# Two residual self-attention layers over images, group norm in the first

A Trainium2 kernel in raw Bass, and a series of changes to it. Each change is traced through the code, then its result is given.

`build` runs `LAYERS * IMAGES` turns; each turn has four head pairs, and each pair has 16 slots, one per head and block of 128 query rows. The tensor engine makes scores, transposed probabilities, projections and `pv` products; ACT does exponentials and high-part rounding, DVE maxima, low parts and sums, Pool the scaling of probabilities and further low parts, and SP the DMAs. All small products share two PSUM banks, `ps_m[0]` and `ps_m[1]`, which `group_banks` hands out alternately in the order of `schedule`. One token per bank in `small_free` lets `start_small` take a bank and its last reader return it; counted semaphores such as `to_act`, `hi_out`, `to_dve` and `o_out` order the other steps. float32r operands are kept as a high and a low part, so several matmuls add up to one product.

## The inputs

The reference program's inputs, by name, type and shape:

~~~text
x: float32 [8, 512, 32, 32]
L0_conv_gn_w: float32 [512]
L0_conv_gn_b: float32 [512]
L0_conv_qkv_w: float32 [1536, 512]
L0_conv_qkv_b: float32 [1536]
L0_conv_proj_w: float32 [512, 512]
L0_conv_proj_b: float32 [512]
L1_conv_w_qkv: float32 [512, 1536]
L1_conv_b_qkv: float32 [1536]
L1_conv_w_proj: float32 [512, 512]
L1_conv_b_proj: float32 [512]
~~~

## The kernel

This version passes the check below.

~~~python
from contextlib import ExitStack
import concourse.bass as bass
from concourse import mybir
F32 = mybir.dt.float32
F32R = mybir.dt.float32r
ALU = mybir.AluOpType
ACT = mybir.ActivationFunctionType
AX_X = mybir.AxisListType.X
P = 128
LAYERS = 2
HEADS = 8
BANK = 512
GROUPS = 32
EPS = 1e-6
HI, LO = 0, 1
SLOTS = 16
STATS_SLOTS = (5, 6, 7, 8, 9, 10, 14, 15)
STATS_PAIR = 1
MOMENTS_SLOT = 4
MEAN_SLOT, VAR_SLOT = 6, 14
NORM_PAIR = 2
NORM_SLOT = 6
X_SLOTS = [(2, 10, 0, 0), (2, 11, 0, 1), (2, 12, 0, 2), (2, 14, 0, 3),
           (2, 15, 1, 0), (3, 0, 1, 1), (3, 3, 1, 2), (3, 4, 1, 3)]
K_OUT_SLOT = 11
O_OUT_SLOTS = (1, 9)
ACC_OUT_SLOT = 4
SPLIT_W = {"v": (3, 4), "o": (6, 7), "q": (10, 11), "k": (14, 15)}
def head_of(u):
    return u % 2
def schedule(p):
    between, after = [None] * SLOTS, [None] * SLOTS
    for u in range(SLOTS):
        if u % 4 == 3:
            between[u] = ("pv", 0, u // 4)
        if u % 4 == 0:
            between[u] = ("pv", 1, (u // 4 - 1) % 4)
    after[0], between[1] = ("vt", 0), ("vt", 1)
    for c in range(4):
        after[2 + c] = ("proj", 1, c)
        after[10 + c] = ("proj", 0, c)
    for u, item in {2: ("q", 0), 5: ("v", 0), 6: ("q", 1), 9: ("k", 0), 10: ("k", 1), 14: ("v", 1)}.items():
        between[u] = item
    if p == STATS_PAIR:
        after[MEAN_SLOT], after[VAR_SLOT] = ("mean",), ("var",)
    return between, after
def group_banks():
    order = [(p, *item) for p in range(4) for pair in zip(*schedule(p)) for item in pair if item]
    assert len(order) % 2 == 0
    return {key: n % 2 for n, key in enumerate(order)}
Q_OUT_SLOT = 1 + schedule(0)[0].index(("q", 1))
def build(nc, x, w, b, gn, pb, y):
    IMAGES, C, T = x.shape
    KC = C // P
    PAIRS = HEADS // 2
    D = C // HEADS
    SCALE = float(D) ** -0.5
    HALF = T // 2
    NC8 = T // P
    TURNS = LAYERS * IMAGES
    assert D == 64 and KC == 4 and PAIRS == 4 and HALF == BANK and NC8 * 2 == SLOTS
    with ExitStack() as ctx:
        def sb(name, shape, dt=F32):
            return ctx.enter_context(nc.sbuf_tensor(name, shape, dt))
        def sem(name):
            return ctx.enter_context(nc.semaphore(name))
        xs = sb("xs", [P, 2, KC, T], F32R)
        raw = sb("raw", [P, KC, T])
        acc = sb("acc", [P, KC, T])
        wt = {n: sb(f"w_{n}", [P, 2, KC, P], F32R) for n in "qkvo"}
        stage = sb("w_stage", [P, KC, P])
        nat = sb("nat", [P, 2, T], F32R)
        qst = sb("q_stack", [P, 2, 2, T], F32R)
        khi = sb("k_hi", [P, 2, 2, T], F32R)
        klo = sb("k_lo", [P, 2, 2, T], F32R)
        vt = sb("v_channels", [P, T])
        vst = sb("v_pixels", [P, NC8, 4, D], F32R)
        probs = [sb(f"probs{i}", [P, T]) for i in range(4)]
        pt = [sb(f"probs_t{n}", [P, 2, NC8, 256], F32R) for n in ("hi", "lo")]
        o_half = sb("o_half", [P, 256])
        o_sum = sb("o_sum", [P, BANK])
        o_hi = sb("o_hi", [P, BANK], F32R)
        o_lo = sb("o_lo", [P, BANK], F32R)
        ident = sb("ident", [P, P])
        averager = sb("averager", [P, P])
        bias = sb("bias", [P, LAYERS * PAIRS, 3])
        gnw = sb("gnw", [P, LAYERS, KC])
        gnb = sb("gnb", [P, LAYERS, KC])
        gate = sb("gate", [P, LAYERS, 2])
        oscale = sb("oscale", [P, LAYERS])
        obias = sb("obias", [P, LAYERS, KC])
        stats = sb("stats", [P, KC, 2, 6])
        moments = sb("moments", [P, KC, 2])
        gmean = sb("gmean", [P, KC])
        cvar = sb("cvar", [P, KC])
        rstd = sb("rstd", [P, KC])
        power = sb("power", [P, KC])
        coef_a0 = sb("coef_a0", [P, KC])
        coef_a = sb("coef_a", [P, KC])
        coef_b = sb("coef_b", [P, KC])
        neg_max = sb("neg_max", [P, 2])
        row_sum = sb("row_sum", [P, 2])
        row_inv = sb("row_inv", [P, 4])
        ps_s = [ctx.enter_context(nc.psum_tensor(f"ps_scores{i}", [P, T], F32)) for i in range(2)]
        ps_t = ctx.enter_context(nc.psum_tensor("ps_transposed", [P, T], F32))
        ps_m = [ctx.enter_context(nc.psum_tensor(f"ps_small{i}", [P, BANK], F32)) for i in range(2)]
        scores_ready = sem("scores_ready")
        scores_free = sem("scores_free")
        max_ready = sem("max_ready")
        exp_done = sem("exp_done")
        inv_ready = sem("inv_ready")
        probs_ready = sem("probs_ready")
        t_ready = sem("t_ready")
        t_hi = sem("t_hi")
        t_lo = sem("t_lo")
        small_free = [sem(f"small_free{i}") for i in range(2)]
        to_act = sem("to_act")
        to_dve = sem("to_dve")
        hi_out = sem("hi_out")
        q_out = sem("q_out")
        k_out = sem("k_out")
        q_stacked = sem("q_stacked")
        k_stacked = sem("k_stacked")
        w_first = [sem(f"w_first{i}") for i in range(3)]
        stage_ready = sem("stage_ready")
        stage_used = sem("stage_used")
        wq_hi = sem("wq_hi")
        wq_lo = sem("wq_lo")
        w_hi = sem("w_hi")
        w_ready = {n: sem(f"w_ready_{n}") for n in "qkvo"}
        o_out = sem("o_out")
        o_hi_done = sem("o_hi_done")
        o_split = sem("o_split")
        acc_ready = [sem(f"acc_ready{c}") for c in range(KC)]
        acc_done = sem("acc_done")
        out_ready = sem("out_ready")
        stored = [sem(f"stored{c}") for c in range(KC)]
        raw_first = [sem(f"raw_first{c}") for c in range(KC)]
        raw_ready = sem("raw_ready")
        raw_used = sem("raw_used")
        dve_own = sem("dve_own")
        moments_ready = sem("moments_ready")
        var_ready = sem("var_ready")
        rstd_ready = sem("rstd_ready")
        coef_ready = sem("coef_ready")
        xn_ready = sem("xn_ready")
        x_hi = sem("x_hi")
        x_split = sem("x_split")
        params = sem("params")
        const_ready = sem("const_ready")
        pool_own = sem("pool_own")
        bank = group_banks()
        KINDS = "qkvo"
        def first_w(t, kind):
            at = acc[:, 2, 0:BANK] if kind == "v" else acc[:, t, KINDS.index(kind) * BANK:(KINDS.index(kind) + 1) * BANK]
            return at.rearrange("p (k m) -> p k m", k=KC)
        block = ctx.enter_context(nc.Block())
        @block.sync
        def _(sp):
            for c in range(KC):
                sp.dma_start(raw[:, c, :], x[0, c * P:(c + 1) * P, :]).then_inc(raw_first[c], 16)
            sp.dma_start(acc[:, 0, :], w[0, :, 0:2, :].rearrange("p s n -> p (s n)")).then_inc(w_first[0], 16)
            sp.dma_start(acc[:, 2, 0:BANK], w[0, :, 2, :]).then_inc(w_first[1], 16)
            sp.dma_start(bias[:], b.rearrange("t p j -> p t j")).then_inc(params, 16)
            sp.dma_start(gnw[:, 0, :], gn[0]).then_inc(params, 16)
            sp.dma_start(gnb[:, 0, :], gn[1]).then_inc(params, 16)
            sp.dma_start(obias[:], pb.rearrange("l p c -> p l c")).then_inc(params, 16)
            sp.dma_start(acc[:, 1, :], w[1, :, 0:2, :].rearrange("p s n -> p (s n)")).then_inc(w_first[2], 16)
            sp.dma_start(stage[:].rearrange("p k m -> p (k m)"), w[1, :, 2, :]).then_inc(stage_ready, 16)
            def stack_q(par):
                sp.wait_ge(q_out, 1).then_inc(q_out, -1)
                for h in range(2):
                    for part in (HI, LO):
                        sp.dma_start(qst[part * D:part * D + D, par, h, :].bitcast(F32), nat[h * D:h * D + D, part, :].bitcast(F32)).then_inc(q_stacked, 16)
            def stack_k(par):
                sp.wait_ge(k_out, 1).then_inc(k_out, -1)
                for h in range(2):
                    for dst, part in ((khi, HI), (klo, LO)):
                        for up in range(2):
                            sp.dma_start(dst[up * D:up * D + D, par, h, :].bitcast(F32), nat[h * D:h * D + D, part, :].bitcast(F32)).then_inc(k_stacked, 16)
            def stage_w(kind, t):
                sp.wait_ge(stage_used, 1).then_inc(stage_used, -1)
                sp.dma_start(stage[:].rearrange("p k m -> p (k m)"),
                             w[bass.ds(t, 1), :, KINDS.index(kind), :].rearrange("o p n -> (o p) n")).then_inc(stage_ready, 16)
            def store(c, at):
                sp.wait_ge(out_ready, 1).then_inc(out_ready, -1)
                sp.dma_start(y[bass.ds(at, 1), c * P:(c + 1) * P, :].rearrange("o p t -> (o p) t"), acc[:, c, :]).then_inc(stored[c], 16)
            def is_stored(c):
                sp.wait_ge(stored[c], 16).then_inc(stored[c], -16)
            def turn(i, layer, source, this, following, next_one):
                layer_next = (i + 1) // IMAGES % LAYERS
                for p in range(PAIRS):
                    g2 = layer * PAIRS + p + 2 if p < 2 else layer_next * PAIRS + p - 2
                    if p == 0:
                        sp.wait_ge(raw_used, 2 * KC).then_inc(raw_used, -2 * KC)
                        sp.dma_start(raw[:], following[bass.ds(next_one, 1)].rearrange("o (c p) t -> p (o c) t", p=P)).then_inc(raw_ready, 16)
                    stage_w("o", layer * PAIRS + p)
                    if p == 0:
                        store(0, i)
                    stack_q((p + 1) % 2)
                    if p == 0:
                        for c in range(1, KC):
                            store(c, i)
                            is_stored(c - 1)
                            sp.dma_start(acc[:, c - 1, :], source[bass.ds(this, 1), (c - 1) * P:c * P, :].rearrange("o p t -> (o p) t")).then_inc(acc_ready[c - 1], 16)
                    stage_w("q", g2)
                    if p == 0:
                        is_stored(KC - 1)
                        sp.dma_start(acc[:, KC - 1, :], source[bass.ds(this, 1), (KC - 1) * P:C, :].rearrange("o p t -> (o p) t")).then_inc(acc_ready[KC - 1], 16)
                    stack_k((p + 1) % 2)
                    stage_w("k", g2)
                    stage_w("v", g2)
            stack_q(0)
            stack_k(0)
            with sp.Fori(0, IMAGES - 1) as i:
                turn(i, 0, x, i, x, i + 1)
            with sp.Fori(IMAGES - 1, IMAGES) as i:
                turn(i, 0, x, i, y, i - IMAGES + 2)
            with sp.Fori(IMAGES, TURNS) as i:
                turn(i, 1, y, i - IMAGES + 1, y, (i + 1) % IMAGES + 1)
            for c in range(KC):
                store(c, TURNS)
            for c in range(KC):
                is_stored(c)
            sp.wait_ge(stage_ready, 16)
        @block.tensor
        def _(pe):
            taken_by = [None, None]
            def start_small(key):
                n = bank[key]
                pe.wait_ge(small_free[n], 1).then_inc(small_free[n], -1)
                taken_by[n] = key
                return ps_m[n]
            def project_in(kind, key, half):
                if half == 0:
                    pe.wait_ge(w_ready[kind], 1).then_inc(w_ready[kind], -1)
                out = start_small(key)
                cols = slice(half * HALF, (half + 1) * HALF)
                terms = [(wl, xl, k) for k in range(KC) for wl, xl in ((HI, HI), (HI, LO), (LO, HI))]
                for n, (wl, xl, k) in enumerate(terms):
                    last = nc.tensor.matmul(out[:], wt[kind][:, wl, k, :], xs[:, xl, k, cols], start=n == 0, stop=n == len(terms) - 1)
                last.then_inc(to_act, 1)
            def scores(u, par):
                pe.wait_ge(scores_free, 1).then_inc(scores_free, -1)
                h, qb = head_of(u), u // 2
                for half in range(2):
                    cols = slice(half * HALF, (half + 1) * HALF)
                    for n, k in enumerate((khi, klo)):
                        last = nc.tensor.matmul(ps_s[u % 2][:, cols], qst[:, par, h, qb * P:(qb + 1) * P], k[:, par, h, cols], start=n == 0, stop=n == 1)
                last.then_inc(scores_ready, 1)
            def transposes(u):
                pe.wait_ge(probs_ready, 1).then_inc(probs_ready, -1)
                for s in range(2):
                    pe.wait_ge(t_lo, 1).then_inc(t_lo, -1)
                    for c in range(4 * s, 4 * s + 4):
                        last = nc.tensor.transpose(ps_t[:, c * P:(c + 1) * P], probs[u % 4][:, c * P:(c + 1) * P], ident[:])
                    last.then_inc(t_ready, 1)
            def attend(key, h):
                out = start_small(key)
                for c in range(NC8):
                    for part in (HI, LO):
                        last = nc.tensor.matmul(out[:, 0:256], vst[:, c, 2 * h:2 * h + 2, :].rearrange("p a d -> p (a d)"), pt[part][:, h, c, :],
                                                start=c == 0 and part == HI, stop=c == NC8 - 1 and part == LO)
                last.then_inc(to_act, 1)
            def turn_v(key, half):
                out = start_small(key)
                for c in range(4):
                    last = nc.tensor.transpose(out[:, c * P:(c + 1) * P], vt[:, (4 * half + c) * P:(4 * half + c + 1) * P], ident[:])
                last.then_inc(to_act, 1)
            def project_out(key, c):
                out = start_small(key)
                for n, (wl, o) in enumerate(((HI, o_hi), (HI, o_lo), (LO, o_hi))):
                    last = nc.tensor.matmul(out[:], wt["o"][:, wl, c, :], o[:], start=n == 0, stop=n == 2)
                last.then_inc(to_dve, 1)
            def group_mean(key):
                pe.wait_ge(moments_ready, 1).then_inc(moments_ready, -1)
                out = start_small(key)
                nc.tensor.matmul(out[:, 0:2 * KC], averager[:], moments[:].rearrange("p c s -> p (c s)"), start=True, stop=True).then_inc(to_dve, 1)
            def group_var(key):
                pe.wait_ge(moments_ready, 1).then_inc(moments_ready, -1)
                out = start_small(key)
                nc.tensor.matmul(out[:, 0:KC], averager[:], cvar[:], start=True, stop=True).then_inc(to_dve, 1)
            def read_out(key):
                if taken_by[bank[key]] == key:
                    pe.wait_ge(small_free[bank[key]], 1)
            def run(key):
                kind = key[1]
                if kind == "pv":
                    attend(key, key[2])
                elif kind == "vt":
                    turn_v(key, key[2])
                elif kind == "proj":
                    if key[2:] == (0, 0):
                        pe.wait_ge(w_ready["o"], 1).then_inc(w_ready["o"], -1)
                    if key[3] == 0:
                        pe.wait_ge(o_split, 1).then_inc(o_split, -1)
                    project_out(key, key[3])
                elif kind in "qkv":
                    project_in(kind, key, key[2])
                elif kind == "mean":
                    group_mean(key)
                elif kind == "var":
                    group_var(key)
            pe.wait_ge(const_ready, 3)
            group_mean((STATS_PAIR, "mean"))
            group_var((STATS_PAIR, "var"))
            for kind, out in (("q", q_out), ("k", k_out), ("v", None)):
                for half in range(2):
                    if kind == "q":
                        pe.wait_ge(x_split, KC).then_inc(x_split, -KC)
                    run((3, kind, half))
                if out is not None:
                    read_out((3, kind, 1))
                    pe.sem_inc(out, 1)
            pe.wait_ge(k_stacked, 128).then_inc(k_stacked, -128)
            for u in range(3):
                scores(u, 0)
            with pe.Fori(0, TURNS):
                for p in range(PAIRS):
                    par = p % 2
                    for u, (between, after) in enumerate(zip(*schedule(p))):
                        transposes(u)
                        if p == 0 and ACC_OUT_SLOT <= u < ACC_OUT_SLOT + KC:
                            read_out((p, "proj", 1, u - ACC_OUT_SLOT))
                            pe.sem_inc(acc_done, 1)
                        if p == PAIRS - 1 and between in (("q", 0), ("q", 1)):
                            pe.wait_ge(x_split, KC).then_inc(x_split, -KC)
                        if between:
                            run((p, *between))
                        if u in O_OUT_SLOTS:
                            read_out((p, "pv", 1, 3 if u == O_OUT_SLOTS[0] else 1))
                            pe.sem_inc(o_out, 1)
                        if u == Q_OUT_SLOT:
                            read_out((p, "q", 1))
                            pe.sem_inc(q_out, 1)
                        if u == K_OUT_SLOT:
                            read_out((p, "k", 1))
                            pe.sem_inc(k_out, 1)
                        if u + 3 == SLOTS:
                            pe.wait_ge(k_stacked, 128).then_inc(k_stacked, -128)
                        scores((u + 3) % SLOTS, par if u + 3 < SLOTS else 1 - par)
                        if after:
                            run((p, *after))
            pe.wait_ge(t_lo, 2).then_inc(t_lo, -2)
            run((0, "pv", 1, 3))
            read_out((0, "pv", 1, 3))
            pe.sem_inc(o_out, 1)
            for c in range(KC):
                run((0, "proj", 1, c))
            read_out((0, "proj", 1, 2))
            read_out((0, "proj", 1, 3))
            pe.sem_inc(acc_done, KC)
        @block.scalar
        def _(act):
            def exps(u):
                act.wait_ge(max_ready, 1).then_inc(max_ready, -1)
                nc.scalar.activation(probs[u % 4][:], ps_s[u % 2][:], ACT.Exp, bias=neg_max[:, u % 2:u % 2 + 1],
                                     accum_out=row_sum[:, u % 2:u % 2 + 1]).then_inc(exp_done, 1)
            def round_qk(p, name, half, bias_ap):
                act.wait_ge(to_act, 1).then_inc(to_act, -1)
                nc.scalar.activation(nat[:, HI, half * HALF:(half + 1) * HALF], ps_m[bank[(p, name, half)]][:], ACT.Identity, bias=bias_ap).then_inc(hi_out, 1)
            def round_v(p, half):
                act.wait_ge(to_act, 1).then_inc(to_act, -1)
                nc.scalar.activation(vst[:, 4 * half:4 * half + 4, 0:4:3, :], ps_m[bank[(p, "vt", half)]][:].rearrange("p (c h d) -> p c h d", c=4, h=2), ACT.Copy).then_inc(hi_out, 1)
            def finish(c, at):
                act.wait_ge(acc_done, 1).then_inc(acc_done, -1)
                nc.scalar.activation(acc[:, c, :], acc[:, c, :], ACT.Identity, bias=obias[:, bass.ds(at, 1), c:c + 1].rearrange("p o c -> p (o c)"),
                                     scale=oscale[:, bass.ds(at, 1)]).then_inc(out_ready, 1)
            def round_t(u):
                h, q = head_of(u), u // 2 % 2 * P
                for s in range(2):
                    act.wait_ge(t_ready, 1).then_inc(t_ready, -1)
                    nc.scalar.activation(pt[HI][:, h, 4 * s:4 * s + 4, q:q + P], ps_t[:, s * BANK:(s + 1) * BANK].rearrange("p (c q) -> p c q", q=P), ACT.Copy).then_inc(t_hi, 1)
            def run(p, item, bias_of):
                if item is None:
                    return
                kind, *where = item
                if kind == "pv":
                    far_half(p, *where)
                elif kind == "vt":
                    round_v(p, where[0])
                elif kind in ("q", "k"):
                    if (kind, *where) == ("k", 0):
                        act.wait_ge(q_stacked, 64).then_inc(q_stacked, -64)
                    round_qk(p, kind, where[0], bias_of("qk".index(kind)))
                elif kind == "v":
                    add_bias_v(p, where[0], bias_of(2))
            def add_bias_v(p, half, bias_ap):
                act.wait_ge(to_act, 1).then_inc(to_act, -1)
                n = bank[(p, "v", half)]
                nc.scalar.activation(vt[:, half * HALF:(half + 1) * HALF], ps_m[n][:], ACT.Identity, bias=bias_ap).then_inc(small_free[n], 1)
            def far_half(p, h, qt):
                act.wait_ge(to_act, 1).then_inc(to_act, -1)
                nc.scalar.activation(o_half[h * D:(h + 1) * D, :], ps_m[bank[(p, "pv", h, qt)]][(1 - h) * D:(2 - h) * D, 0:256], ACT.Copy).then_inc(hi_out, 1)
            def normalise(c):
                nc.scalar.activation(raw[:, c, :], raw[:, c, :], ACT.Identity, bias=coef_b[:, c:c + 1], scale=coef_a[:, c:c + 1]).then_inc(xn_ready, 1)
            def round_w(kind, source):
                nc.scalar.activation(wt[kind][:, HI], source, ACT.Copy, scale=SCALE if kind == "q" else 1.0).then_inc(wq_hi if kind == "q" else w_hi, 1)
            def round_staged(kind):
                act.wait_ge(stage_ready, 16).then_inc(stage_ready, -16)
                round_w(kind, stage[:])
            def round_o():
                act.wait_ge(o_out, 1).then_inc(o_out, -1)
                nc.scalar.activation(o_hi[:], o_sum[:], ACT.Copy).then_inc(o_hi_done, 1)
            act.wait_ge(w_first[0], 16)
            round_w("q", first_w(0, "q"))
            round_w("k", first_w(0, "k"))
            act.wait_ge(w_first[1], 16)
            round_w("v", first_w(0, "v"))
            act.wait_ge(coef_ready, 1).then_inc(coef_ready, -1)
            for c in range(KC):
                normalise(c)
            for kind in "qkv":
                for half in range(2):
                    run(3, (kind, half), lambda j: bias[:, 0, j:j + 1])
                if kind == "q":
                    act.wait_ge(w_first[2], 16)
                if kind != "v":
                    round_w(kind, first_w(1, kind))
            exps(0)
            exps(1)
            with act.Fori(0, TURNS) as i:
                layer = i // IMAGES
                layer_next = (i + 1) // IMAGES % LAYERS
                layer_last = (i + TURNS - 1) // IMAGES % LAYERS
                for p in range(PAIRS):
                    pair = layer * PAIRS + p + 1 if p < 3 else layer_next * PAIRS
                    def bias_of(j):
                        return bias[:, bass.ds(pair, 1), j:j + 1].rearrange("p o j -> p (o j)")
                    after_last = None
                    for u, (between, after) in enumerate(zip(*schedule(p))):
                        if u - 1 in O_OUT_SLOTS:
                            round_o()
                        run(p, after_last, bias_of)
                        round_t(u)
                        exps((u + 2) % SLOTS)
                        run(p, between, bias_of)
                        after_last = after
                        if p == 0 and ACC_OUT_SLOT <= u < ACC_OUT_SLOT + KC:
                            finish(u - ACC_OUT_SLOT, layer_last)
                        for kind, (hi_slot, _) in SPLIT_W.items():
                            if u == hi_slot:
                                round_staged(kind)
                        if p == NORM_PAIR and NORM_SLOT <= u < NORM_SLOT + KC:
                            if u == NORM_SLOT:
                                act.wait_ge(coef_ready, 1).then_inc(coef_ready, -1)
                            normalise(u - NORM_SLOT)
            far_half(0, 1, 3)
            round_o()
            for c in range(KC):
                finish(c, LAYERS - 1)
        @block.vector
        def _(dve):
            def own(instruction):
                instruction.then_inc(dve_own, 1)
                dve.wait_ge(dve_own, 1).then_inc(dve_own, -1)
            def maxima(u):
                dve.wait_ge(scores_ready, 1).then_inc(scores_ready, -1)
                nc.vector.tensor_reduce(neg_max[:, u % 2:u % 2 + 1], ps_s[u % 2][:], AX_X, ALU.max, negate=True).then_inc(max_ready, 1)
            def inverse(u):
                dve.wait_ge(exp_done, 1).then_inc(exp_done, -1)
                dve.sem_inc(scores_free, 1)
                nc.vector.reciprocal(row_inv[:, u % 4:u % 4 + 1], row_sum[:, u % 2:u % 2 + 1]).then_inc(inv_ready, 1)
            def rest_qk(p, name, half, bias_ap):
                dve.wait_ge(hi_out, 1).then_inc(hi_out, -1)
                n = bank[(p, name, half)]
                cols = slice(half * HALF, (half + 1) * HALF)
                nc.vector.scalar_tensor_tensor(out=nat[:, LO, cols], in0=ps_m[n][:], scalar=bias_ap, in1=nat[:, HI, cols].bitcast(F32),
                                               op0=ALU.add, op1=ALU.subtract).then_inc(small_free[n], 1)
            def sum_halves(p, h, qt):
                dve.wait_ge(hi_out, 1).then_inc(hi_out, -1)
                n = bank[(p, "pv", h, qt)]
                rows = slice(h * D, (h + 1) * D)
                nc.vector.tensor_tensor(o_sum[rows, (qt % 2) * 256:(qt % 2 + 1) * 256], ps_m[n][rows, 0:256], o_half[rows, :], ALU.add).then_inc(small_free[n], 1)
            def add_projection(p, half, c):
                dve.wait_ge(to_dve, 1).then_inc(to_dve, -1)
                n = bank[(p, "proj", half, c)]
                cols = slice(half * HALF, (half + 1) * HALF)
                nc.vector.tensor_tensor(acc[:, c, cols], ps_m[n][:], acc[:, c, cols], ALU.add).then_inc(small_free[n], 1)
            def channel_stats(n):
                c, half = n // 2, n % 2
                nc.vector.bn_stats(stats[:, c, half, :], raw[:, c, half * HALF:(half + 1) * HALF]).then_inc(dve_own, 1)
            def channel_moments():
                dve.wait_ge(dve_own, 2 * KC).then_inc(dve_own, -2 * KC)
                for c in range(KC):
                    last = nc.vector.bn_aggr(moments[:, c, :], stats[:, c])
                last.then_inc(moments_ready, 1)
            def last_step():
                dve.wait_ge(dve_own, 1).then_inc(dve_own, -1)
            def group_mean():
                dve.wait_ge(to_dve, 1).then_inc(to_dve, -1)
                n = bank[(STATS_PAIR, "mean")]
                own(nc.vector.tensor_copy(gmean[:], ps_m[n][:, 0:2 * KC].rearrange("p (c s) -> p c s", s=2)[:, :, 0]))
                dve.sem_inc(small_free[n], 1)
            def deviation():
                nc.vector.tensor_tensor(cvar[:], moments[:, :, 0], gmean[:], ALU.subtract).then_inc(dve_own, 1)
            def deviation_squared():
                last_step()
                nc.vector.tensor_tensor(cvar[:], cvar[:], cvar[:], ALU.mult).then_inc(dve_own, 1)
            def channel_variance():
                last_step()
                nc.vector.tensor_tensor(cvar[:], cvar[:], moments[:, :, 1], ALU.add).then_inc(moments_ready, 1)
            def group_variance():
                dve.wait_ge(to_dve, 1).then_inc(to_dve, -1)
                n = bank[(STATS_PAIR, "var")]
                own(nc.vector.tensor_scalar(rstd[:], ps_m[n][:, 0:KC], EPS, None, ALU.add))
                dve.sem_inc(small_free[n], 1)
                dve.sem_inc(var_ready, 1)
            def coef_1(at):
                dve.wait_ge(rstd_ready, 1).then_inc(rstd_ready, -1)
                nc.vector.tensor_tensor(coef_a0[:], rstd[:], gnw[:, bass.ds(at, 1), :].rearrange("p o c -> p (o c)"), ALU.mult).then_inc(dve_own, 1)
            def coef_2(at):
                last_step()
                nc.vector.tensor_tensor(coef_b[:], gmean[:], coef_a0[:], ALU.mult).then_inc(dve_own, 1)
            def coef_3(at):
                last_step()
                nc.vector.tensor_tensor(coef_b[:], gnb[:, bass.ds(at, 1), :].rearrange("p o c -> p (o c)"), coef_b[:], ALU.subtract).then_inc(dve_own, 1)
            def coef_4(at):
                last_step()
                nc.vector.tensor_scalar(coef_b[:], coef_b[:], gate[:, bass.ds(at, 1), 0:1].rearrange("p o c -> p (o c)"), None, ALU.mult).then_inc(dve_own, 1)
            def coef_5(at):
                last_step()
                nc.vector.tensor_scalar(coef_a[:], coef_a0[:], gate[:, bass.ds(at, 1), 0:1].rearrange("p o c -> p (o c)"),
                                        gate[:, bass.ds(at, 1), 1:2].rearrange("p o c -> p (o c)"), ALU.mult, ALU.add).then_inc(coef_ready, 1)
            def round_x(half, c):
                cols = slice(half * HALF, (half + 1) * HALF)
                nc.vector.tensor_copy(xs[:, HI, c, cols], raw[:, c, cols]).then_inc(x_hi, 1)
            def rest_wq(source):
                dve.wait_ge(wq_hi, 1).then_inc(wq_hi, -1)
                nc.vector.scalar_tensor_tensor(out=wt["q"][:, LO], in0=source, scalar=SCALE, in1=wt["q"][:, HI].bitcast(F32),
                                               op0=ALU.mult, op1=ALU.subtract).then_inc(wq_lo, 1)
            def pass_wq():
                dve.wait_ge(wq_lo, 1).then_inc(wq_lo, -1)
                dve.sem_inc(w_ready["q"], 1)
            def rest_v(p, half):
                dve.wait_ge(hi_out, 1).then_inc(hi_out, -1)
                n = bank[(p, "vt", half)]
                nc.vector.tensor_tensor(vst[:, 4 * half:4 * half + 4, 1:3, :], ps_m[n][:].rearrange("p (c h d) -> p c h d", c=4, h=2),
                                        vst[:, 4 * half:4 * half + 4, 0:4:3, :].bitcast(F32), ALU.subtract).then_inc(small_free[n], 1)
            def rest_t(u):
                h, q = head_of(u), u // 2 % 2 * P
                for s in range(2):
                    dve.wait_ge(t_hi, 1).then_inc(t_hi, -1)
                    nc.vector.tensor_tensor(pt[LO][:, h, 4 * s:4 * s + 4, q:q + P], ps_t[:, s * BANK:(s + 1) * BANK].rearrange("p (c q) -> p c q", q=P),
                                            pt[HI][:, h, 4 * s:4 * s + 4, q:q + P].bitcast(F32), ALU.subtract).then_inc(t_lo, 1)
            def run(p, item, bias_of):
                if item is None:
                    return
                kind, *where = item
                if kind == "pv":
                    sum_halves(p, *where)
                elif kind == "vt":
                    rest_v(p, where[0])
                elif kind in ("q", "k"):
                    rest_qk(p, kind, where[0], bias_of("qk".index(kind)))
                elif kind == "proj":
                    half, c = where
                    if p == 0 and half == 0:
                        dve.wait_ge(acc_ready[c], 16).then_inc(acc_ready[c], -16)
                    add_projection(p, half, c)
            nc.vector.memset(vst[:].rearrange("p c a d -> p (c a d)").bitcast(F32), 0.0)
            nc.vector.memset(acc[:, 2, BANK:], 0.0)
            nc.vector.memset(acc[:, 3, :], 0.0)
            nc.vector.memset(o_sum[:], 0.0)
            nc.vector.memset(gate[:, 0, 0:1], 1.0)
            nc.vector.memset(gate[:, 0, 1:2], 0.0)
            nc.vector.memset(gate[:, 1, 0:1], 0.0)
            nc.vector.memset(gate[:, 1, 1:2], 1.0)
            nc.vector.memset(gnw[:, 1, :], 0.0)
            nc.vector.memset(gnb[:, 1, :], 0.0)
            nc.vector.memset(oscale[:, 0:1], 2.0 ** -0.5)
            own(nc.vector.memset(oscale[:, 1:2], 1.0))
            dve.wait_ge(params, 64)
            own(nc.vector.tensor_scalar(bias[:, :, 0], bias[:, :, 0], SCALE, None, ALU.mult))
            own(nc.vector.tensor_scalar(obias[:, 0, :], obias[:, 0, :], oscale[:, 0:1], None, ALU.mult))
            for n in range(2):
                dve.sem_inc(small_free[n], 1)
            dve.sem_inc(scores_free, 2)
            dve.sem_inc(t_lo, 2)
            rest_wq(first_w(0, "q"))
            pass_wq()
            for c in range(KC):
                dve.wait_ge(raw_first[c], 16)
                channel_stats(2 * c)
                channel_stats(2 * c + 1)
            channel_moments()
            group_mean()
            deviation()
            deviation_squared()
            channel_variance()
            group_variance()
            for step in (coef_1, coef_2, coef_3, coef_4, coef_5):
                step(0)
            dve.wait_ge(xn_ready, KC).then_inc(xn_ready, -KC)
            for half in range(2):
                for c in range(KC):
                    round_x(half, c)
            for kind in "qk":
                for half in range(2):
                    run(3, (kind, half), lambda j: bias[:, 0, j:j + 1])
                if kind == "q":
                    rest_wq(first_w(1, "q"))
                    pass_wq()
            maxima(0)
            maxima(1)
            inverse(0)
            inverse(1)
            with dve.Fori(0, TURNS) as i:
                layer = i // IMAGES
                layer_next = (i + 1) // IMAGES % LAYERS
                for p in range(PAIRS):
                    pair = layer * PAIRS + p + 1 if p < 3 else layer_next * PAIRS
                    def bias_of(j):
                        return bias[:, bass.ds(pair, 1), j:j + 1].rearrange("p o j -> p (o j)")
                    after_last = None
                    for u, (between, after) in enumerate(zip(*schedule(p))):
                        if p == STATS_PAIR and u == MEAN_SLOT + 1:
                            group_mean()
                        if p == STATS_PAIR and u == VAR_SLOT + 1:
                            group_variance()
                        maxima((u + 2) % SLOTS)
                        rest_t(u)
                        run(p, after_last, bias_of)
                        inverse((u + 2) % SLOTS)
                        run(p, between, bias_of)
                        after_last = after
                        if u == SPLIT_W["q"][1]:
                            rest_wq(stage[:])
                        if u == SPLIT_W["q"][1] + 1:
                            pass_wq()
                            dve.sem_inc(stage_used, 1)
                        if p == 0 and u in STATS_SLOTS:
                            if u == STATS_SLOTS[0]:
                                dve.wait_ge(raw_ready, 16).then_inc(raw_ready, -16)
                            channel_stats(STATS_SLOTS.index(u))
                        if p == STATS_PAIR and u == MOMENTS_SLOT:
                            channel_moments()
                        if p == STATS_PAIR and MEAN_SLOT + 1 < u <= MEAN_SLOT + 4:
                            (deviation, deviation_squared, channel_variance)[u - MEAN_SLOT - 2]()
                        if p == NORM_PAIR and 0 < u < NORM_SLOT:
                            (coef_1, coef_2, coef_3, coef_4, coef_5)[u - 1](layer_next)
                        for *at, half, c in X_SLOTS:
                            if at == [p, u]:
                                if half == 0:
                                    dve.wait_ge(xn_ready, 1).then_inc(xn_ready, -1)
                                round_x(half, c)
            sum_halves(0, 1, 3)
            for c in range(KC):
                add_projection(0, 1, c)
        @block.gpsimd
        def _(pool):
            def own(instruction):
                instruction.then_inc(pool_own, 1)
                pool.wait_ge(pool_own, 1).then_inc(pool_own, -1)
            def scale_probs(u):
                pool.wait_ge(inv_ready, 1).then_inc(inv_ready, -1)
                nc.gpsimd.tensor_tensor(probs[u % 4][:], probs[u % 4][:], row_inv[:, u % 4:u % 4 + 1].to_broadcast([P, T]), ALU.mult).then_inc(probs_ready, 1)
            def rest_o():
                pool.wait_ge(o_hi_done, 1).then_inc(o_hi_done, -1)
                nc.gpsimd.tensor_tensor(o_lo[:], o_sum[:], o_hi[:].bitcast(F32), ALU.subtract).then_inc(o_split, 1)
            def rest_x(half, c):
                pool.wait_ge(x_hi, 1).then_inc(x_hi, -1)
                cols = slice(half * HALF, (half + 1) * HALF)
                own(nc.gpsimd.tensor_tensor(xs[:, LO, c, cols], raw[:, c, cols], xs[:, HI, c, cols].bitcast(F32), ALU.subtract))
                pool.sem_inc(x_split, 1)
                pool.sem_inc(raw_used, 1)
            def rest_w(kind, source):
                pool.wait_ge(w_hi, 1).then_inc(w_hi, -1)
                own(nc.gpsimd.tensor_tensor(wt[kind][:, LO], source, wt[kind][:, HI].bitcast(F32), ALU.subtract))
                pool.sem_inc(w_ready[kind], 1)
            def inverse_root():
                pool.wait_ge(var_ready, 1).then_inc(var_ready, -1)
                nc.gpsimd.tensor_tensor(rstd[:], rstd[:], power[:], ALU.pow).then_inc(rstd_ready, 1)
            own(nc.gpsimd.memset(ident[:], 0.0))
            nc.gpsimd.affine_select(out=ident[:], in_=ident[:], compare_op=ALU.not_equal, fill=1.0, base=0,
                                    pattern=[[-1, P]], channel_multiplier=1).then_inc(const_ready, 1)
            per_group = C // GROUPS
            own(nc.gpsimd.memset(averager[:], 1.0 / per_group))
            by_group = averager[:].rearrange("p (g m) -> p g m", m=per_group)
            own(nc.gpsimd.affine_select(out=by_group, in_=by_group, compare_op=ALU.is_ge, fill=0.0, base=0,
                                        pattern=[[-per_group, P // per_group], [0, per_group]], channel_multiplier=1))
            nc.gpsimd.affine_select(out=by_group, in_=by_group, compare_op=ALU.is_ge, fill=0.0, base=per_group - 1,
                                    pattern=[[per_group, P // per_group], [0, per_group]], channel_multiplier=-1).then_inc(const_ready, 1)
            nc.gpsimd.memset(power[:], -0.5)
            nc.gpsimd.memset(wt["o"][:].rearrange("p a k m -> p (a k m)").bitcast(F32), 0.0)
            nc.gpsimd.memset(pt[HI][:, 1].rearrange("p c q -> p (c q)").bitcast(F32), 0.0)
            own(nc.gpsimd.memset(pt[LO][:, 1].rearrange("p c q -> p (c q)").bitcast(F32), 0.0))
            pool.sem_inc(const_ready, 1)
            for kind in "kv":
                rest_w(kind, first_w(0, kind))
            inverse_root()
            for half in range(2):
                for c in range(KC):
                    rest_x(half, c)
            rest_w("k", first_w(1, "k"))
            scale_probs(0)
            scale_probs(1)
            with pool.Fori(0, TURNS):
                for p in range(PAIRS):
                    for u in range(SLOTS):
                        if u - 1 in O_OUT_SLOTS:
                            rest_o()
                        for kind in "kvo":
                            if u == SPLIT_W[kind][1]:
                                rest_w(kind, stage[:])
                                pool.sem_inc(stage_used, 1)
                        for n in range(len(X_SLOTS)):
                            x_pair, x_slot, half, c = X_SLOTS[n]
                            if (p, u) == (x_pair + (x_slot + 1) // SLOTS, (x_slot + 1) % SLOTS):
                                rest_x(half, c)
                        scale_probs((u + 2) % SLOTS)
                        if p == NORM_PAIR and u == 0:
                            inverse_root()
            rest_o()
def kernel(x, L0_conv_gn_w, L0_conv_gn_b, L0_conv_qkv_w, L0_conv_qkv_b, L0_conv_proj_w, L0_conv_proj_b,
           L1_conv_w_qkv, L1_conv_b_qkv, L1_conv_w_proj, L1_conv_b_proj):
    import numpy as np
    import concourse.bacc as bacc
    from concourse.bass_utils import run_bass_kernel_spmd
    B, C, H, W = x.shape
    pairs, d = HEADS // 2, C // HEADS
    def lay_in(w_in, w_out):
        q = np.asarray(w_in).reshape(C // P, P, pairs, 2, 3, d).transpose(2, 1, 4, 0, 3, 5).reshape(pairs, P, 3, C)
        o = np.asarray(w_out).reshape(pairs, P, 1, C)
        return np.concatenate([q, o], 2)
    def lay_bias(v):
        return np.asarray(v).reshape(pairs, 2, 3, d).transpose(0, 1, 3, 2).reshape(pairs, P, 3)
    def lay_channels(v):
        return np.asarray(v).reshape(C // P, P).T
    arrays = {
        "x": np.asarray(x).reshape(B, C, H * W),
        "w": np.concatenate([lay_in(np.asarray(L0_conv_qkv_w).T, np.asarray(L0_conv_proj_w).T), lay_in(L1_conv_w_qkv, L1_conv_w_proj)]),
        "b": np.concatenate([lay_bias(L0_conv_qkv_b), lay_bias(L1_conv_b_qkv)]),
        "gn": np.stack([lay_channels(L0_conv_gn_w), lay_channels(L0_conv_gn_b)]),
        "pb": np.stack([lay_channels(L0_conv_proj_b), lay_channels(L1_conv_b_proj)]),
    }
    arrays = {k: np.ascontiguousarray(a) for k, a in arrays.items()}
    nc = bacc.Bacc("TRN2", target_bir_lowering=False, num_devices=1)
    aps = [nc.dram_tensor(n, a.shape, mybir.dt.from_np(a.dtype), kind="ExternalInput").ap() for n, a in arrays.items()]
    y = nc.dram_tensor("y", (2 * B + 1, C, H * W), F32, kind="ExternalOutput").ap()
    build(nc, *aps, y)
    r = run_bass_kernel_spmd(nc, [arrays], core_ids=[0])
    return r.results[0]["y"][B + 1:].reshape(B, C, H, W)
~~~

## The check

Each version is built for the chip and then run in the instruction-level simulator with its race detector on. The run must end, and the outputs must be finite and agree with the reference within bounds. A version can fail by a data race (a PSUM bank conflict among them), a semaphore race, a deadlock, NaN or inf, wrong values, a read of memory that it has not written, or a refusal by the build. The simulator fills memory that was never written with NaN and refuses most reads of bytes that still belong to an earlier tile.

## Change 1, to the kernel above

~~~diff
--- before.py
+++ after.py
@@ -225,11 +225,9 @@
             sp.wait_ge(stage_ready, 16)
         @block.tensor
         def _(pe):
-            taken_by = [None, None]
             def start_small(key):
                 n = bank[key]
                 pe.wait_ge(small_free[n], 1).then_inc(small_free[n], -1)
-                taken_by[n] = key
                 return ps_m[n]
             def project_in(kind, key, half):
                 if half == 0:
@@ -281,8 +279,7 @@
                 out = start_small(key)
                 nc.tensor.matmul(out[:, 0:KC], averager[:], cvar[:], start=True, stop=True).then_inc(to_dve, 1)
             def read_out(key):
-                if taken_by[bank[key]] == key:
-                    pe.wait_ge(small_free[bank[key]], 1)
+                pe.wait_ge(small_free[bank[key]], 1)
             def run(key):
                 kind = key[1]
                 if kind == "pv":
@@ -320,22 +317,24 @@
                     par = p % 2
                     for u, (between, after) in enumerate(zip(*schedule(p))):
                         transposes(u)
+                        if u == Q_OUT_SLOT:
+                            read_out((p, "q", 1))
+                            pe.sem_inc(q_out, 1)
+                        if u == K_OUT_SLOT:
+                            read_out((p, "k", 1))
+                            pe.sem_inc(k_out, 1)
                         if p == 0 and ACC_OUT_SLOT <= u < ACC_OUT_SLOT + KC:
-                            read_out((p, "proj", 1, u - ACC_OUT_SLOT))
+                            if u == ACC_OUT_SLOT + KC - 1:
+                                read_out((p, "proj", 1, KC - 1))
                             pe.sem_inc(acc_done, 1)
                         if p == PAIRS - 1 and between in (("q", 0), ("q", 1)):
                             pe.wait_ge(x_split, KC).then_inc(x_split, -KC)
                         if between:
                             run((p, *between))
                         if u in O_OUT_SLOTS:
-                            read_out((p, "pv", 1, 3 if u == O_OUT_SLOTS[0] else 1))
+                            if u == O_OUT_SLOTS[1]:
+                                read_out((p, "pv", 1, 1))
                             pe.sem_inc(o_out, 1)
-                        if u == Q_OUT_SLOT:
-                            read_out((p, "q", 1))
-                            pe.sem_inc(q_out, 1)
-                        if u == K_OUT_SLOT:
-                            read_out((p, "k", 1))
-                            pe.sem_inc(k_out, 1)
                         if u + 3 == SLOTS:
                             pe.wait_ge(k_stacked, 128).then_inc(k_stacked, -128)
                         scores((u + 3) % SLOTS, par if u + 3 < SLOTS else 1 - par)
@@ -619,8 +618,8 @@
                         if p == STATS_PAIR and u == VAR_SLOT + 1:
                             group_variance()
                         maxima((u + 2) % SLOTS)
+                        run(p, after_last, bias_of)
                         rest_t(u)
-                        run(p, after_last, bias_of)
                         inverse((u + 2) % SLOTS)
                         run(p, between, bias_of)
                         after_last = after
~~~

The change drops `taken_by`, makes `read_out` always wait, moves the `q_out` and `k_out` steps earlier, omits some `read_out` calls, and runs `after_last` before `rest_t` on the vector engine. Two things are to be checked: whether each `q_out`, `k_out`, `o_out` and `acc_done` follows the last read of its PSUM bank, and whether the new vector order meets every `hi_out` and `t_hi` wait.

`q1` holds bank 1 from slot 6, and the next item takes bank 0, so slot 7's `read_out` waits for `rest_qk`. `k1` and its successor `proj(0,0)` use opposite banks, so slot 11's wait, ahead of `pv(0,2)`, is for `k1`. `pv(1,1)` and `k0` differ too, which covers the second `o_out`. Before the first, `vt1` takes bank 0, and its `start_small` waits until `pv(1,3)` is read. In pair 0 `proj(1,0)` to `proj(1,3)` all use bank 0: the `acc_done` steps of slots 4 to 6 follow the successor's `start_small`, and slot 7 waits for the fourth ahead of `pv(0,1)`. Every signal follows its last read.

ACT's order in a slot is `after_last`, `round_t(u)`, `exps`, `between`; DVE's is now `after_last`, `rest_t(u)`, `inverse`, `between`. `hi_out` is raised and taken in one order, and `t_hi` twice on each side. The `after_last` item was issued in tensor slot u-1, before `transposes(u)`, and needs no `rest_t(u)`; the `t_lo` from `rest_t(u)` serves `transposes(u+1)`. No wait closes a circle.

Verdict: it passes the check.

Result: the version passed the check.

## Change 2, on top of change 1

~~~diff
--- before.py
+++ after.py
@@ -14,10 +14,8 @@
 EPS = 1e-6
 HI, LO = 0, 1
 SLOTS = 16
-STATS_SLOTS = (5, 6, 7, 8, 9, 10, 14, 15)
 STATS_PAIR = 1
-MOMENTS_SLOT = 4
-MEAN_SLOT, VAR_SLOT = 6, 14
+MEAN_SLOT, VAR_SLOT = 9, 15
 NORM_PAIR = 2
 NORM_SLOT = 6
 X_SLOTS = [(2, 10, 0, 0), (2, 11, 0, 1), (2, 12, 0, 2), (2, 14, 0, 3),
@@ -38,8 +36,8 @@
     after[0], between[1] = ("vt", 0), ("vt", 1)
     for c in range(4):
         after[2 + c] = ("proj", 1, c)
-        after[10 + c] = ("proj", 0, c)
-    for u, item in {2: ("q", 0), 5: ("v", 0), 6: ("q", 1), 9: ("k", 0), 10: ("k", 1), 14: ("v", 1)}.items():
+        after[11 + c] = ("proj", 0, c)
+    for u, item in {2: ("q", 0), 5: ("q", 1), 6: ("v", 0), 9: ("k", 0), 10: ("k", 1), 14: ("v", 1)}.items():
         between[u] = item
     if p == STATS_PAIR:
         after[MEAN_SLOT], after[VAR_SLOT] = ("mean",), ("var",)
@@ -323,6 +321,9 @@
                         if u == K_OUT_SLOT:
                             read_out((p, "k", 1))
                             pe.sem_inc(k_out, 1)
+                        if u in O_OUT_SLOTS:
+                            read_out((p, "pv", 1, 3 if u == O_OUT_SLOTS[0] else 1))
+                            pe.sem_inc(o_out, 1)
                         if p == 0 and ACC_OUT_SLOT <= u < ACC_OUT_SLOT + KC:
                             if u == ACC_OUT_SLOT + KC - 1:
                                 read_out((p, "proj", 1, KC - 1))
@@ -331,10 +332,6 @@
                             pe.wait_ge(x_split, KC).then_inc(x_split, -KC)
                         if between:
                             run((p, *between))
-                        if u in O_OUT_SLOTS:
-                            if u == O_OUT_SLOTS[1]:
-                                read_out((p, "pv", 1, 1))
-                            pe.sem_inc(o_out, 1)
                         if u + 3 == SLOTS:
                             pe.wait_ge(k_stacked, 128).then_inc(k_stacked, -128)
                         scores((u + 3) % SLOTS, par if u + 3 < SLOTS else 1 - par)
@@ -428,11 +425,11 @@
                         return bias[:, bass.ds(pair, 1), j:j + 1].rearrange("p o j -> p (o j)")
                     after_last = None
                     for u, (between, after) in enumerate(zip(*schedule(p))):
-                        if u - 1 in O_OUT_SLOTS:
-                            round_o()
                         run(p, after_last, bias_of)
                         round_t(u)
                         exps((u + 2) % SLOTS)
+                        if u in O_OUT_SLOTS:
+                            round_o()
                         run(p, between, bias_of)
                         after_last = after
                         if p == 0 and ACC_OUT_SLOT <= u < ACC_OUT_SLOT + KC:
@@ -502,11 +499,10 @@
             def group_variance():
                 dve.wait_ge(to_dve, 1).then_inc(to_dve, -1)
                 n = bank[(STATS_PAIR, "var")]
-                own(nc.vector.tensor_scalar(rstd[:], ps_m[n][:, 0:KC], EPS, None, ALU.add))
-                dve.sem_inc(small_free[n], 1)
-                dve.sem_inc(var_ready, 1)
+                nc.vector.tensor_scalar(rstd[:], ps_m[n][:, 0:KC], EPS, None, ALU.add).then_inc(var_ready, 1)
             def coef_1(at):
                 dve.wait_ge(rstd_ready, 1).then_inc(rstd_ready, -1)
+                dve.sem_inc(small_free[bank[(STATS_PAIR, "var")]], 1)
                 nc.vector.tensor_tensor(coef_a0[:], rstd[:], gnw[:, bass.ds(at, 1), :].rearrange("p o c -> p (o c)"), ALU.mult).then_inc(dve_own, 1)
             def coef_2(at):
                 last_step()
@@ -613,10 +609,6 @@
                         return bias[:, bass.ds(pair, 1), j:j + 1].rearrange("p o j -> p (o j)")
                     after_last = None
                     for u, (between, after) in enumerate(zip(*schedule(p))):
-                        if p == STATS_PAIR and u == MEAN_SLOT + 1:
-                            group_mean()
-                        if p == STATS_PAIR and u == VAR_SLOT + 1:
-                            group_variance()
                         maxima((u + 2) % SLOTS)
                         run(p, after_last, bias_of)
                         rest_t(u)
@@ -628,14 +620,16 @@
                         if u == SPLIT_W["q"][1] + 1:
                             pass_wq()
                             dve.sem_inc(stage_used, 1)
-                        if p == 0 and u in STATS_SLOTS:
-                            if u == STATS_SLOTS[0]:
+                        if p == STATS_PAIR and u < 2 * KC:
+                            if u == 0:
                                 dve.wait_ge(raw_ready, 16).then_inc(raw_ready, -16)
-                            channel_stats(STATS_SLOTS.index(u))
-                        if p == STATS_PAIR and u == MOMENTS_SLOT:
+                            channel_stats(u)
+                        if p == STATS_PAIR and u == 2 * KC:
                             channel_moments()
-                        if p == STATS_PAIR and MEAN_SLOT + 1 < u <= MEAN_SLOT + 4:
-                            (deviation, deviation_squared, channel_variance)[u - MEAN_SLOT - 2]()
+                        if p == STATS_PAIR and MEAN_SLOT < u <= MEAN_SLOT + 4:
+                            (group_mean, deviation, deviation_squared, channel_variance)[u - MEAN_SLOT - 1]()
+                        if p == NORM_PAIR and u == 0:
+                            group_variance()
                         if p == NORM_PAIR and 0 < u < NORM_SLOT:
                             (coef_1, coef_2, coef_3, coef_4, coef_5)[u - 1](layer_next)
                         for *at, half, c in X_SLOTS:
@@ -697,19 +691,18 @@
             with pool.Fori(0, TURNS):
                 for p in range(PAIRS):
                     for u in range(SLOTS):
-                        if u - 1 in O_OUT_SLOTS:
+                        scale_probs((u + 2) % SLOTS)
+                        if u in O_OUT_SLOTS:
                             rest_o()
                         for kind in "kvo":
                             if u == SPLIT_W[kind][1]:
                                 rest_w(kind, stage[:])
                                 pool.sem_inc(stage_used, 1)
-                        for n in range(len(X_SLOTS)):
-                            x_pair, x_slot, half, c = X_SLOTS[n]
-                            if (p, u) == (x_pair + (x_slot + 1) // SLOTS, (x_slot + 1) % SLOTS):
-                                rest_x(half, c)
-                        scale_probs((u + 2) % SLOTS)
                         if p == NORM_PAIR and u == 0:
                             inverse_root()
+                        for *at, half, c in X_SLOTS:
+                            if at == [p, u]:
+                                rest_x(half, c)
             rest_o()
 def kernel(x, L0_conv_gn_w, L0_conv_gn_b, L0_conv_qkv_w, L0_conv_qkv_b, L0_conv_proj_w, L0_conv_proj_b,
            L1_conv_w_qkv, L1_conv_b_qkv, L1_conv_w_proj, L1_conv_b_proj):
~~~

The change reschedules projections, q/v halves and statistics, moves `round_o`, `rest_o` and `rest_x` to other slots, and returns the variance bank's `small_free` in `coef_1`. Two things are to be checked: whether `o_hi` and `o_lo` stay unchanged until every `project_out` reading them ends, and whether that `small_free` increment is reached without the vector engine first waiting on work that needs the bank.

`proj(1,3)` reads `o_hi` and `o_lo` on bank 0, which `pv(0,1)` retakes in slot 7, before the `o_out` of slot 9. `proj(0,3)`, in slot 14, has its bank retaken by the next pair's `pv(1,3)`, or by `var` in pair 1, before the next `o_out`. Both buffers hold. `rest_o`, however, also reads `o_sum`. In pair 0, `between[11]` is `pv(0,2)` on bank 0, whose `sum_halves` overwrites rows 0-63, columns 0-255 of `o_sum`. The tensor engine first waits on this `o_split` for `proj(0,0)`, now in `after[11]`, behind `pv(0,2)`. `transposes(11)` needs `scale_probs(11)`, which Pool issues just ahead of slot 9's `rest_o`; `scale_probs(12)`, behind it, is needed in slot 12. Nothing orders the overwrite after Pool's read, so `o_sum` races.

`var` holds bank 1. In pair 2 `vt0` needs bank 1, ACT's `round_v` waits for `vt0`, and DVE's `rest_v` in slot 1 waits for `round_v`, ahead of `coef_1`, which alone returns the bank. That circle is a deadlock, but it lies two pairs later than the race.

Verdict: it fails with a data race.

Result: the version failed with a data race.

~~~text
RaceCondition: Single-core race (core 0)
WRITE(o_sum) without proper synchronization with prior op READ(o_sum) which is Pool instruction #42, but this WRITE is only synchronized with Pool instructions through #41.
Prior Instruction I-4695 :  PL TensorTensor out=[dt.float32r@o_lo_set:[[512, 128], [1, 512]]] in=[dt.float32@o_sum_set:[[512, 128], [1, 512]], dt.float32@o_hi_set:[[512, 128], [1, 512]]] op=AluOpType.subtract  update:S[o_split]++1
Current Instruction I-3818 : DVE TensorTensor out=[dt.float32@o_sum_set:[[512, 64], [1, 256]]] in=[dt.float32@ps_small0_set:[[512, 64], [1, 256]], dt.float32@o_half_set:[[256, 64], [1, 256]]] op=AluOpType.add  update:S[small_free0]++1
~~~

## Change 3, on top of change 1

~~~diff
--- before.py
+++ after.py
@@ -14,10 +14,8 @@
 EPS = 1e-6
 HI, LO = 0, 1
 SLOTS = 16
-STATS_SLOTS = (5, 6, 7, 8, 9, 10, 14, 15)
 STATS_PAIR = 1
-MOMENTS_SLOT = 4
-MEAN_SLOT, VAR_SLOT = 6, 14
+MEAN_SLOT, VAR_SLOT = 9, 15
 NORM_PAIR = 2
 NORM_SLOT = 6
 X_SLOTS = [(2, 10, 0, 0), (2, 11, 0, 1), (2, 12, 0, 2), (2, 14, 0, 3),
@@ -39,7 +37,7 @@
     for c in range(4):
         after[2 + c] = ("proj", 1, c)
         after[10 + c] = ("proj", 0, c)
-    for u, item in {2: ("q", 0), 5: ("v", 0), 6: ("q", 1), 9: ("k", 0), 10: ("k", 1), 14: ("v", 1)}.items():
+    for u, item in {2: ("q", 0), 5: ("q", 1), 6: ("v", 0), 9: ("k", 0), 10: ("k", 1), 14: ("v", 1)}.items():
         between[u] = item
     if p == STATS_PAIR:
         after[MEAN_SLOT], after[VAR_SLOT] = ("mean",), ("var",)
@@ -323,6 +321,9 @@
                         if u == K_OUT_SLOT:
                             read_out((p, "k", 1))
                             pe.sem_inc(k_out, 1)
+                        if u in O_OUT_SLOTS:
+                            read_out((p, "pv", 1, 3 if u == O_OUT_SLOTS[0] else 1))
+                            pe.sem_inc(o_out, 1)
                         if p == 0 and ACC_OUT_SLOT <= u < ACC_OUT_SLOT + KC:
                             if u == ACC_OUT_SLOT + KC - 1:
                                 read_out((p, "proj", 1, KC - 1))
@@ -331,10 +332,6 @@
                             pe.wait_ge(x_split, KC).then_inc(x_split, -KC)
                         if between:
                             run((p, *between))
-                        if u in O_OUT_SLOTS:
-                            if u == O_OUT_SLOTS[1]:
-                                read_out((p, "pv", 1, 1))
-                            pe.sem_inc(o_out, 1)
                         if u + 3 == SLOTS:
                             pe.wait_ge(k_stacked, 128).then_inc(k_stacked, -128)
                         scores((u + 3) % SLOTS, par if u + 3 < SLOTS else 1 - par)
@@ -428,11 +425,11 @@
                         return bias[:, bass.ds(pair, 1), j:j + 1].rearrange("p o j -> p (o j)")
                     after_last = None
                     for u, (between, after) in enumerate(zip(*schedule(p))):
-                        if u - 1 in O_OUT_SLOTS:
-                            round_o()
                         run(p, after_last, bias_of)
                         round_t(u)
                         exps((u + 2) % SLOTS)
+                        if u in O_OUT_SLOTS:
+                            round_o()
                         run(p, between, bias_of)
                         after_last = after
                         if p == 0 and ACC_OUT_SLOT <= u < ACC_OUT_SLOT + KC:
@@ -613,10 +610,6 @@
                         return bias[:, bass.ds(pair, 1), j:j + 1].rearrange("p o j -> p (o j)")
                     after_last = None
                     for u, (between, after) in enumerate(zip(*schedule(p))):
-                        if p == STATS_PAIR and u == MEAN_SLOT + 1:
-                            group_mean()
-                        if p == STATS_PAIR and u == VAR_SLOT + 1:
-                            group_variance()
                         maxima((u + 2) % SLOTS)
                         run(p, after_last, bias_of)
                         rest_t(u)
@@ -628,14 +621,16 @@
                         if u == SPLIT_W["q"][1] + 1:
                             pass_wq()
                             dve.sem_inc(stage_used, 1)
-                        if p == 0 and u in STATS_SLOTS:
-                            if u == STATS_SLOTS[0]:
+                        if p == STATS_PAIR and u < 2 * KC:
+                            if u == 0:
                                 dve.wait_ge(raw_ready, 16).then_inc(raw_ready, -16)
-                            channel_stats(STATS_SLOTS.index(u))
-                        if p == STATS_PAIR and u == MOMENTS_SLOT:
+                            channel_stats(u)
+                        if p == STATS_PAIR and u == 2 * KC:
                             channel_moments()
-                        if p == STATS_PAIR and MEAN_SLOT + 1 < u <= MEAN_SLOT + 4:
-                            (deviation, deviation_squared, channel_variance)[u - MEAN_SLOT - 2]()
+                        if p == STATS_PAIR and MEAN_SLOT < u <= MEAN_SLOT + 4:
+                            (group_mean, deviation, deviation_squared, channel_variance)[u - MEAN_SLOT - 1]()
+                        if p == NORM_PAIR and u == 0:
+                            group_variance()
                         if p == NORM_PAIR and 0 < u < NORM_SLOT:
                             (coef_1, coef_2, coef_3, coef_4, coef_5)[u - 1](layer_next)
                         for *at, half, c in X_SLOTS:
@@ -681,7 +676,6 @@
             nc.gpsimd.affine_select(out=by_group, in_=by_group, compare_op=ALU.is_ge, fill=0.0, base=per_group - 1,
                                     pattern=[[per_group, P // per_group], [0, per_group]], channel_multiplier=-1).then_inc(const_ready, 1)
             nc.gpsimd.memset(power[:], -0.5)
-            nc.gpsimd.memset(wt["o"][:].rearrange("p a k m -> p (a k m)").bitcast(F32), 0.0)
             nc.gpsimd.memset(pt[HI][:, 1].rearrange("p c q -> p (c q)").bitcast(F32), 0.0)
             own(nc.gpsimd.memset(pt[LO][:, 1].rearrange("p c q -> p (c q)").bitcast(F32), 0.0))
             pool.sem_inc(const_ready, 1)
@@ -697,19 +691,18 @@
             with pool.Fori(0, TURNS):
                 for p in range(PAIRS):
                     for u in range(SLOTS):
-                        if u - 1 in O_OUT_SLOTS:
+                        scale_probs((u + 2) % SLOTS)
+                        if u in O_OUT_SLOTS:
                             rest_o()
                         for kind in "kvo":
                             if u == SPLIT_W[kind][1]:
                                 rest_w(kind, stage[:])
                                 pool.sem_inc(stage_used, 1)
-                        for n in range(len(X_SLOTS)):
-                            x_pair, x_slot, half, c = X_SLOTS[n]
-                            if (p, u) == (x_pair + (x_slot + 1) // SLOTS, (x_slot + 1) % SLOTS):
-                                rest_x(half, c)
-                        scale_probs((u + 2) % SLOTS)
                         if p == NORM_PAIR and u == 0:
                             inverse_root()
+                        for *at, half, c in X_SLOTS:
+                            if at == [p, u]:
+                                rest_x(half, c)
             rest_o()
 def kernel(x, L0_conv_gn_w, L0_conv_gn_b, L0_conv_qkv_w, L0_conv_qkv_b, L0_conv_proj_w, L0_conv_proj_b,
            L1_conv_w_qkv, L1_conv_b_qkv, L1_conv_w_proj, L1_conv_b_proj):
~~~

The change reschedules the q/v halves and the statistics, moves `round_o`, `rest_o` and `rest_x` to other slots, and removes the initial memset of `wt["o"]`. Two things are to be checked: whether all of `wt["o"]` is written before the first `project_out` reads it, and whether `x_split` can reach its count for `("q", 1)` in its new slot of the last pair.

`wt["o"]` has two writers left: `round_staged` on ACT in slot 6 and `rest_w` on Pool in slot 7, from the `(6, 7)` in `SPLIT_W`. Its first reader is `("proj", 1, 0)`, in `after[2]` of pair 0 of the first turn. `run` waits on `w_ready["o"]` only when `key[2:] == (0, 0)`; this key ends in `(1, 0)`, so it waits on `o_split` and `small_free`, not on `w_ready["o"]`. ACT reaches slot 6 only through `round_t(3)`, which needs `transposes(3)`, issued behind that projection. So `project_out` reads `w_o` before anything has written it.

On a chip the product would reach only `acc`, then `y[0]` through `finish` and `store`. `acc` is reloaded, no turn loads `y[0]`, and `kernel` drops it, so only the simulator's rule is broken.

Pair 3 takes `x_split` 4 in slot 2 and 4 in slot 5. Pool raises it at (2,10), (2,11), (2,12), (2,14), then (2,15), (3,0), (3,3), (3,4). The last needs DVE's `round_x` of slot 4, which rests on tensor work up to slot 4. That count is reached.

Verdict: it reads memory that it has not written, or goes out of bounds.

Result: the version read memory that it had not written, or went out of bounds.

~~~text
RuntimeError: Attempt to read data for sbuf tensor w_o (id: 12) accessed memory that's uninitialized
~~~
